# A change to a kernel

A Trainium2 kernel in raw Bass. Each change is traced through the code before it is run; then its result is given, and at the end why.

## The inputs

From the reference program:

~~~python
kernel_name = 'mk_gnn_resnorm_d4_gnn_r32_20a787'
~~~

The reference program's inputs, by name, type and shape:

~~~text
x: float32 [6250, 64]
src: int32 [100000]
dst: int32 [100000]
edge_attr_32: float32 [100000, 32]
edge_type_2: int32 [100000]
L0_gnn_relation_emb: float32 [2, 64]
L0_gnn_att_w: float32 [128, 1]
L0_gnn_att_b: float32 [1]
L0_gnn_W_w: float32 [64, 64]
L0_gnn_W_b: float32 [64]
L1_gnn_W_std: float32 [64, 64]
L1_gnn_a_src_std: float32 [64]
L1_gnn_a_dst_std: float32 [64]
L1_gnn_b_std: float32 [64]
L1_gnn_W_skip: float32 [128, 64]
L1_gnn_a_src_skip: float32 [64]
L1_gnn_a_dst_skip: float32 [64]
L1_gnn_b_skip: float32 [64]
L2_gnn_Wq: float32 [64, 64]
L2_gnn_bq: float32 [64]
L2_gnn_Wk: float32 [64, 64]
L2_gnn_bk: float32 [64]
L2_gnn_Wf: float32 [64, 64]
L2_gnn_bf: float32 [64]
L3_gnn_Wq: float32 [3, 64, 64]
L3_gnn_Wk: float32 [3, 64, 64]
L3_gnn_Wv: float32 [3, 64, 64]
L3_gnn_Wo: float32 [3, 64, 64]
L3_gnn_We: float32 [3, 32, 4]
L3_gnn_Wem: float32 [3, 160, 32]
L3_gnn_bem: float32 [3, 32]
L3_gnn_gn: float32 [3, 64]
L3_gnn_bn: float32 [3, 64]
L3_gnn_ge: float32 [3, 32]
L3_gnn_be: float32 [3, 32]
~~~

## The kernel

This version passes the check below. Parts that the changes do not touch are left out, as marked.

~~~python
from contextlib import ExitStack, contextmanager
import math
import numpy as np
import concourse.bass as bass
from concourse import mybir
F32 = mybir.dt.float32
I32 = mybir.dt.int32
BF16 = mybir.dt.bfloat16
F32R = mybir.dt.float32r
ALU = mybir.AluOpType
ACT = mybir.ActivationFunctionType
AX = mybir.AxisListType
P = 128
N, E, D, DE, NH = 6250, 100000, 64, 32, 4
C = -(-N // P)
NP = P * C
K = 28
CHUNKS = 28
KT = K * CHUNKS
# ... lines 20 to 22 left out
REP = 4
# ... lines 24 to 27 left out
class Link:
    def __init__(self, eng, sem, base=0):
        self.eng, self.sem, self.base, self.n = eng, sem, base, 0
    def __call__(self, ins):
        self.n += 1
        ins.then_inc(self.sem, 1)
        self.eng.wait_ge(self.sem, self.base + self.n)
# ... lines 35 to 71 left out
    def signals(self, names, pairs="", prefix=""):
# ... lines 73 to 75 left out
    def sbuf(self, name, shape, dtype=F32):
        return self.ctx.enter_context(scratch(self.nc, name, shape, dtype))
# ... lines 78 to 106 left out
def bc(ap, n):
    return ap.unsqueeze(len(ap.shape)).to_broadcast([*ap.shape, n])
def mid(ap, n):
    return ap.unsqueeze(1).to_broadcast([ap.shape[0], n, ap.shape[1]])
def flat(ap):
    return ap.rearrange("p a b -> p (a b)")
MASK_ROWS = 16
PE_COLS = 8
ADDED = K - PE_COLS
# ... lines 116 to 118 left out
COLUMN_RING = 2
NG = 7
KEY_W = KT // NG
# ... lines 122 to 132 left out
    return (work, later), (halves, dict(pairs=[P, 2, ADDED, P], hot_pe=[P, PE_COLS, P], heads=[P, 2, PE_COLS, D]))
# ... lines 134 to 137 left out
        halves, pairs = ph.shared("hots", *hots)
        later.update(pairs)
        later["b_rows"] = ph.sbuf("b_rows", [P, 2, K, D])[:]
        first, keys = ph.shared("keys", dict(turn=[P, KT], turned=[P, NG, P]), dict(keys=[P, K, P]))
# ... lines 142 to 144 left out
        later.update(sc_neg=ph.sbuf("sc_neg", [P, CHUNKS, PE_COLS])[:], sc_c=ph.sbuf("sc_c", [P, CHUNKS, PE_COLS])[:],
                     sc_s=ph.sbuf("sc_s", [P, CHUNKS, PE_COLS])[:], sc_rel=ph.sbuf("sc_rel", [P, CHUNKS, PE_COLS])[:])
        banks = ph.psum("banks", [P, 8, 512])[:]
        g.key = ph.sbuf("key", [P, KT])
        g.ones = ph.sbuf("ones", [P, P])
        g.before, g.after = ph.sbuf("before", [P, P]), ph.sbuf("after", [P, P])
        ph.now = ph.block(drained=False)
# ... lines 152 to 159 left out
    b_rows, turn, turned, sc_neg, sc_c, sc_s, sc_rel = (later[n] for n in "b_rows turn turned sc_neg sc_c sc_s sc_rel".split())
# ... lines 161 to 174 left out
    zeros = ph.sbuf("zeros", [P, 1568])
# ... lines 176 to 241 left out
        gp.iota(kpos, [[1, KT]], base=0, channel_multiplier=KT).then_inc(s["pool_link"], 1)
# ... lines 243 to 249 left out
        link = Link(v, s["dve_link"])
# ... lines 251 to 310 left out
        for part, ids in enumerate((hi_f, lo_f)):
# ... lines 312 to 397 left out
    KG = [(k, k + 4) for k in range(0, ADDED, 4)]
# ... lines 399 to 405 left out
    b_rows, pairs, earlier, sums, prod, keys = (tiles[n] for n in "b_rows pairs earlier sums prod keys".split())
    found_d, member_c, member_s, xa, hot_pe, heads = (
        tiles[n] for n in "found_d member_c member_s xa hot_pe heads".split())
    sc_neg, sc_c, sc_s, sc_rel = (tiles[n] for n in "sc_neg sc_c sc_s sc_rel".split())
    b_f = ph.sbuf("b_f", [P, 2, D, K])
# ... lines 411 to 419 left out
    dot = ph.sbuf("dot", [P, C])
    prime = ph.sbuf("prime", [1, 2 * REP])
    found = ph.sbuf("found", [P, PE_COLS])
# ... lines 423 to 436 left out
    LINKS = 11
# ... lines 438 to 582 left out
        def add_column(q0, i, end=False):
# ... lines 584 to 617 left out
        act.sem_inc(s["b_turned"], 1)
# ... lines 619 to 696 left out
        gp.wait_ge(s["x_spread"], 16 * C)
GC = C // NG
# ... lines 699 to 708 stand in the diff
SET = C // SETS
RING = 6
# ... lines 711 to 717 stand in the diff
    R = D + 2 * H
    TW = {"gat": D + 2, "dot": 2 * D, "multi": 2 * D + DE if update else 2 * D}[kind]
    BW = {"gat": 1, "dot": D, "multi": D + DE if update else D}[kind]
    EW = DE if kind == "multi" else 1
    tiles = dict(b_f=[P, 2, BW, K], values=[P, 2, R, K], state=[P, K, R], e_rows=[P, 2, K, EW],
# ... lines 723 to 731 stand in the diff
    return dict(rows=[P, 2, K, TW]), tiles
class Picks:
    def __init__(self, nc, g, ph, kind, ahead, cols=None):
# ... lines 735 to 741 stand in the diff
            self.hot = ph.sbuf("hot", [P, 2, X // 2, SETS, P], F32R)
            self.pair = ph.sbuf("pair", [P, 2, SETS, KF, SET], F32R)
        else:
            self.hot = ph.sbuf("hot", [P, 2, X, SETS, P], F32R)
            self.pair = g.pair
# ... lines 747 to 753 stand in the diff
    act.wait_ge(pk.s["keys_loaded"], 16 * n)
    for j in range(SETS):
        last = nc.scalar.activation(pk.hot[:, place, :, j, :], pk.keys[:], ACT.Abs,
                                    bias=g.row[:, j * SET:j * SET + 1], scale=-1.0)
    last.then_inc(pk.s["hot_link"], 1)
def one_hots_end(nc, act, pk, n, place):
    X = pk.X
    act.wait_ge(pk.s["hot_link"], n)
    for i0, i1 in ((0, X // 2), (X // 2, X)):
        part = pk.hot[:, place, i0:i1].rearrange("p x s e -> p (x s e)")
        last = nc.scalar.activation(part, part, ACT.Relu, bias=1.0, scale=-1.0)
    last.then_inc(pk.s["hot_made"], 1)
def half_hots(nc, g, act, pk, n, m, first=False):
    if not first:
        act.wait_ge(pk.s["cols_done"], pk.X * (n - 2) + 2 * (m + 1))
    act.wait_ge(pk.s["keys_loaded"], 16 * n)
    for j in range(SETS):
        last = nc.scalar.activation(pk.hot[:, m, :, j, :], pk.keys[:, 2 * m:2 * m + 2, :], ACT.Abs,
                                    bias=g.row[:, j * SET:j * SET + 1], scale=-1.0)
# ... lines 773 to 778 stand in the diff
    link(nc.vector.tensor_scalar(heads.bitcast(I32), part.bitcast(I32), HIGH, None, ALU.bitwise_and))
    nc.vector.tensor_copy(pk.pair[:, 0, j].rearrange("p w c -> p c w"), heads)
    nc.vector.tensor_tensor(pk.pair[:, 1, j].rearrange("p w c -> p c w"), part, heads,
                            ALU.subtract).then_inc(pk.s["pairs_made"], 1)
    v.wait_ge(pk.s["pairs_made"], j + 1)
# ... lines 784 to 786 left out
def edges(nc, g, ph, banks, rows, tiles, ready, kind, pk=None, a=None, update=False, clear=None, ahead=0, cols=None):
    H = NH if kind == "multi" else 1
    FZ = D + H
    R = FZ + H
# ... lines 791 to 795 left out
    BW = spread.shape[1]
    seed0 = D + 1 if kind == "gat" else 0
    states = g.d_e72 if kind == "multi" else g.d_e66
    multi = kind == "multi"
    EW = DE if multi else 1
    G4 = K // 4
    HALVES = ((0, 4), (4, G4))
    wide_rows = kind != "gat"
    MR = SPREAD_ROWS if wide_rows else 1
# ... lines 805 to 812 stand in the diff
        SCANS = [(f, min(f + FR, FZ), 0) for f in range(0, FZ, FR)]
    FA = SCANS[len(SCANS) // 2 - 1][1]
    X = pk.X if pk else 0
    EARLY = X // 2
    KG = K - X
    s = ph.signals("pool_steps sp_steps we_read state_init dve_link logits_done exps_done loaded e_turned e_copied "
# ... lines 819 to 833 stand in the diff
    given = ph.sbuf("given", [P, FZ])
    carry = ph.sbuf("carry", [P, D]) if kind != "gat" else None
# ... lines 836 to 839 left out
    stat = ph.sbuf("stat", [P, 2, K])
# ... lines 841 to 858 stand in the diff
    ps_eT, ps_em, ps_both, ps_same, ps_w, ps_keep = (
        banks[:, 0], banks[:, 1:3], banks[:, 1:4], banks[:, 5, 256:], banks[:, 5], banks[:, 6:8])
    if kind == "gat":
# ... lines 862 to 865 left out
    weights = ps_w[:, 0:H * K].rearrange("p (h k) -> p h k", k=K)
    keep_z = ps_w[:, H * K:2 * H * K].rearrange("p (h k) -> p h k", k=K)
# ... lines 868 to 876 stand in the diff
    block = ph.now
    def pairs(eng, body):
        with eng.Fori(0, LOOPS - 1 if X else LOOPS) as t:
            for b in range(2):
                body(t, b, True)
        if X:
            for b in range(2):
                body(LOOPS - 1, b, False)
    @block.sync
    def _(sp):
        if multi:
            sp.dma_start(w_cat[:], a["w_cat"]).then_inc(s["loaded"], 16)
            if not update:
# ... lines 890 to 896 stand in the diff
            sp.wait_ge(s["zeros_set"], 1)
        sp.wait_ge(ready["spread_done"], 16 * C)
        if update:
            sp.dma_start(em_rows[:, 0], edge_rows(g.d_em)[:, 0:K, :]).then_inc(s["em_loaded"][0], 16)
        for c in range(2):
            if c:
                sp.wait_ge(s["b_turned"], c)
            sp.dma_start(b_rows[:], edge_rows(spread)[:, c * K:c * K + K, :]).then_inc(s["b_loaded"], 16)
        def one(t, b, more):
            chunk = 2 * t + b
            cols = bass.ds(chunk * K, K)
            if multi:
# ... lines 909 to 911 left out
                sp.dma_start(e_rows[:, b], edge_rows(g.d_edge)[:, cols, :]).then_inc(s["e_loaded"][b], 16)
            sp.wait_ge(s["b_turned"], chunk + 2)
            sp.dma_start(b_rows[:], edge_rows_after(spread, 2 * K)[:, cols, :]).then_inc(s["b_loaded"], 16)
            if update:
                sp.sem_inc(s["sp_steps"], 1)
                sp.wait_ge(s["norm_filled"], chunk + 1)
# ... lines 918 to 924 stand in the diff
                    sp.wait_ge(picks["hot_made"], chunk + AH + 3)
                    sp.dma_start(keys, step_keys(g, X, chunk + AH + 4 + AT)).then_inc(picks["keys_loaded"], 16)
            if clear is not None:
                sp.dma_start(edge_rows(clear)[:, cols, :], mid(zeros[:], K)).then_inc(s["e_stored"][b], 16)
# ... lines 929 to 934 left out
        if update:
            sp.wait_ge(s["em_loaded"][0], 16 * (CHUNKS + 1))
# ... lines 937 to 940 left out
    def _(gp):
# ... lines 942 to 951 left out
        with gp.Fori(1 if X else 0, LOOPS) as t:
            for b in range(2):
                gather(t, b, KG)
        gp.wait_ge(ready["spread_done"], 16 * C)
# ... lines 956 to 978 stand in the diff
            act.wait_ge(s["em_copied"], chunk + 2)
            act.dma_start(edge_rows(g.d_em)[:, cols, :], em_out[:]).then_inc(s["em_stored"][0], 16)
        def turn_b(chunk, b):
# ... lines 982 to 988 stand in the diff
            if update:
                act.dma_start(prime[0:1, 2 + b:3 + b], g.d_x[0:1, 0:1]).then_inc(s["e_stored"][b], 16)
        if multi:
            act.dma_start(prime[0:1, 4:5], g.d_x[0:1, 0:1]).then_inc(s["em_stored"][0], 16)
        act.wait_ge(s["state_init"], 1)
        if wide_rows:
            widen_mask(0)
        for b in range(2):
# ... lines 997 to 1002 stand in the diff
            if dot and (more or b == 0):
                half_hots(nc, g, act, pk, chunk + 2, 1)
            if multi and not update:
                turn_e(chunk)
            if update:
# ... lines 1008 to 1010 left out
                nc.scalar.activation(sq[:], norm, ACT.Square).then_inc(s["squared"], 1)
# ... lines 1012 to 1015 left out
                act.dma_start(edge_rows(g.d_edge)[:, cols, :], e_rows[:, b]).then_inc(s["e_stored"][b], 16)
            if wide_rows:
                act.wait_ge(s["q_done"], chunk + 1)
# ... lines 1019 to 1025 stand in the diff
            if multi:
                nc.scalar.activation(keep_z[:, :, 1:], factors[:, 0, :, 1:], ACT.Exp)
            nc.scalar.activation(first_f[:], factors[:, 0, :, 0], ACT.Exp).then_inc(s["exps_done"], 1)
            for h in range(H):
                wide = nc.scalar.activation(keep[:, h * FR:(h + 1) * FR, 1:], mid(factors[:, 0, h, 1:], FR), ACT.Exp)
# ... lines 1031 to 1037 stand in the diff
            else:
                act.wait_ge(s["spread_done"], (PARTS + 1) * (chunk + 1) + 1)
            if update:
# ... lines 1041 to 1046 left out
            nc.scalar.copy(state[:, :, FA:], values[:, b, FA:, :].rearrange("p f k -> p k f")).then_inc(s["states_turned"], 1)
            act.wait_ge(s["states_turned"], chunk + 3)
# ... lines 1049 to 1054 stand in the diff
        act.wait_ge(s["stored"], 16 * (CHUNKS + 1))
        for b in range(2):
            if update:
                act.wait_ge(s["e_stored"][b], 16 * (LOOPS + 1))
        if multi:
            act.wait_ge(s["em_stored"][0], 16 * (CHUNKS + 1))
    @block.tensor
    def _(pe):
        def columns(n, place, first=False):
            pe.wait_ge(picks["hot_made"], n)
            for i in range(X):
                users = [x for x in range(X) if bank_of[x] == bank_of[i]]
                if i > users[0]:
                    pe.wait_ge(picks["cols_taken"], X * (n - 1) + users[0] + 1)
                elif not first:
                    pe.wait_ge(picks["cols_taken"], X * (n - 2) + users[-1] + 1)
                for j in range(SETS):
                    for part in range(2):
                        mm = nc.tensor.matmul(ps_cols[i], hot[:, place, i, j, :], flat(g.pair[:, part, j]),
                                              start=(j, part) == (0, 0), stop=(j, part) == (SETS - 1, 1))
                mm.then_inc(picks["cols_done"], 1)
        def wide_columns(n, first=False):
            for i in range(X):
                pe.wait_ge(picks["hot_made"], 2 * (n - 1) + i // 2 + 1)
                if not first or i >= 2:
                    pe.wait_ge(picks["cols_taken"], X * (n - 1) + i - 1)
                for h in range(2):
                    for j in range(SETS):
                        for part in range(2):
                            mm = nc.tensor.matmul(ps_cols[i][:, h], hot[:, i // 2, i % 2, j, :],
# ... lines 1085 to 1091 stand in the diff
                for b in range(2):
                    wide_columns(2 * t + b + 2)
            wide_columns(CHUNKS)
            pe.wait_ge(picks["cols_taken"], X * CHUNKS)
        elif X:
            pe.wait_ge(picks["pairs_made"], SETS)
# ... lines 1098 to 1103 left out
        def join_tails():
            pe.wait_ge(s["tails_wide"], 1)
            if multi:
                pe.wait_ge(s["em_copied"], CHUNKS + 1)
            nc.tensor.transpose(ps_t[0:FZ, 0:P], g.tail[:, 0:FZ], g.ident[:])
            nc.tensor.transpose(ps_t[0:FZ, P:2 * P], wide[:], g.ident[:]).then_inc(s["tails_turned"], 1)
            pe.wait_ge(s["tails_joined"], 1)
            nc.tensor.transpose(ps_b[:, 0:FZ], sm[:, 0:P], g.ident[0:FZ, 0:FZ])
            nc.tensor.transpose(ps_b[:, FZ:2 * FZ], mx[:, 0:P], g.ident[0:FZ, 0:FZ]).then_inc(s["tails_given"], 1)
        if not multi:
            join_tails()
# ... lines 1115 to 1123 stand in the diff
                mm.then_inc(s["e_turned"], 1)
        def sums(chunk, b, round_):
            pe.wait_ge(s["em_copied"], chunk + 1)
# ... lines 1127 to 1131 left out
            for i, (q0, q1) in enumerate(HALVES):
                mm = nc.tensor.matmul(ps_em[:, i, 0:(q1 - q0) * P], g.ident[:], em_rows[:, 0, 4 * q0:4 * q1, :],
                                      start=False, stop=False)
            mm.then_inc(s["norm_filled"], 1)
            pe.wait_ge(s["gathered"][b], 16 * KG * (round_ + 1))
            for i, (q0, q1) in enumerate(HALVES):
# ... lines 1138 to 1143 stand in the diff
                if update:
                    sums(chunk, b, t)
                    pe.wait_ge(s["e_ready"][b], t + 1)
                else:
                    pe.wait_ge(s["e_loaded"][b], 16 * (t + 1))
                turn(chunk, b)
                pe.wait_ge(s["em_copied"], chunk + 1)
                for i, q0, q1 in THIRDS:
                    for q in range(q0, q1):
                        if q % 4 == 0:
                            pe.wait_ge(s["e_copied"], 2 * chunk + q // 4 + 1)
                        mm = nc.tensor.matmul(ps_both[:, i, (q - q0) * (16 + P):(q - q0 + 1) * (16 + P)], e_T[:, q, :], w_cat[:],
# ... lines 1156 to 1162 stand in the diff
            if i == 0:
                link(nc.vector.tensor_tensor(member[:], mid(g.iota[:, 0:SET], X),
                                             bc(g.in_set[:, n + AT - 1, PICKED - X:], SET), ALU.is_equal))
            v.wait_ge(picks["cols_done"], X * (n - 1) + i + 1)
            nc.vector.tensor_tensor(found.rearrange("p (h w) c -> p h w c", h=2),
                                    ps_cols[i].rearrange("p h (w c) -> p h w c", c=SET),
                                    member[:, i].unsqueeze(1).unsqueeze(1).to_broadcast([P, 2, HALF, SET]),
# ... lines 1170 to 1175 stand in the diff
                                             ALU.is_equal))
            for i in range(i0, i1):
                v.wait_ge(picks["cols_done"], X * (n - 1) + i + 1)
                nc.vector.tensor_tensor(found[:, i - i0], ps_cols[i].rearrange("p (w c) -> p w c", c=SET),
                                        mid(member[:, i], TW), ALU.mult).then_inc(picks["cols_taken"], 1)
            v.wait_ge(picks["cols_taken"], X * (n - 1) + i1)
# ... lines 1182 to 1185 left out
            v.sem_inc(s["rows_used"][b], 1)
        if dot:
# ... lines 1188 to 1194 stand in the diff
            nc.vector.memset(zeros[:], 0.0).then_inc(s["zeros_set"], 1)
        nc.vector.memset(maxima[:], -BIG)
        nc.vector.memset(values[:, 1], 0.0)
# ... lines 1198 to 1205 left out
        v.sem_inc(s["em_copied"], 1)
# ... lines 1207 to 1209 left out
        def spread_value(chunk, b, start, before):
            v.wait_ge(s["b_turned"], chunk + 1)
            first = b_f[:, b, :, 0]
# ... lines 1213 to 1215 left out
            part = flat(b_f[:, b])
# ... lines 1217 to 1226 left out
        def spread_q(b, i):
            for f0 in range(0, HEAD_ROWS, MR):
                last = nc.vector.tensor_tensor_scan(ps_q[:, f0 * K:(f0 + MR) * K], ps_same[:, 0:MR * K],
# ... lines 1230 to 1237 left out
        def first_em(chunk, b, before):
            v.wait_ge(s["b_turned"], chunk + 1)
            first = b_f[:, b, D:, 0]
            nc.vector.scalar_tensor_tensor(first, before, g.same[:, bass.ds(chunk * K, 1)], first,
                                           ALU.mult, ALU.add).then_inc(s["em_first"], 1)
        def spread_em(chunk, b):
            v.wait_ge(s["em_first"], chunk + 1)
            v.wait_ge(s["mask_ready"], chunk + 1)
            for f0 in range(D, BW, MR):
# ... lines 1247 to 1253 stand in the diff
                take(n, 0, at, 0, EARLY, link)
                take(n, 0, at, EARLY, X, link)
            take(AH + 1, 0, KG, 0, EARLY, link)
            v.wait_ge(ready["spread_done"], 16 * C)
            v.wait_ge(ready["seeded"], 16)
        if wide_rows:
            nc.vector.tensor_copy(carry[:], g.seed[:, 0:D]).then_inc(s["carried"], 1)
        else:
            spread_value(0, 0, 0, g.seed[:, seed0:seed0 + BW])
# ... lines 1263 to 1269 stand in the diff
            link = Link(v, s["dve_link"], chunk * LINKS)
            G, B, V = rows[:, b], b_f[:, b].rearrange("p f k -> p k f"), values[:, b]
# ... lines 1272 to 1280 left out
            v.wait_ge(s["gathered"][b], 16 * (KG * (t + 1) - (X * AH if X and b == 0 else 0)))
# ... lines 1282 to 1327 left out
            if multi:
                v.wait_ge(s["we_ready"], chunk + 1)
# ... lines 1330 to 1332 left out
            for h in range(H):
                last = nc.vector.tensor_tensor_scan(maxima[:, h, 1:], cut_c, logits[:, h], maxima[:, h, 0:1],
# ... lines 1335 to 1337 left out
            link(nc.vector.tensor_tensor(factors[:, 0], maxima[:, :, 0:K], mid(cut_c, H), ALU.add))
            nc.vector.tensor_tensor(factors[:, 0], factors[:, 0], maxima[:, :, 1:], ALU.subtract).then_inc(s["logits_done"], 1)
            v.wait_ge(s["logits_done"], chunk + 1)
# ... lines 1341 to 1347 stand in the diff
            nc.vector.tensor_tensor(V[:, 0:D, :].rearrange("p (h d) k -> p h d k", h=H),
                                    G[:, :, v0:v0 + D].rearrange("p k (h d) -> p h d k", h=H),
                                    weights.unsqueeze(2).to_broadcast([P, H, HF, K]),
# ... lines 1351 to 1356 stand in the diff
            nc.vector.tensor_tensor(given[:, 0:D].rearrange("p (h d) -> p h d", h=H),
                                    before[:, 0:D].rearrange("p (h d) -> p h d", h=H),
# ... lines 1359 to 1366 left out
            for f0, f1, m in SCANS:
                last = nc.vector.tensor_tensor_scan(flat(V[:, f0:f1, :]), flat(keep[:, m:m + f1 - f0, :]),
                                                    flat(V[:, f0:f1, :]), 0.0, ALU.mult, ALU.add)
                if f1 == FA:
                    last.then_inc(s["states_half"], 1)
            last.then_inc(s["states_done"], 1)
            v.wait_ge(s["states_done"], chunk + 1)
# ... lines 1374 to 1380 stand in the diff
        nc.vector.memset(mx[:, 0:1], -BIG)
        nc.vector.memset(sm[:, 0:1], 0.0)
        nc.vector.tensor_copy(g.tail[:, 0:R], values[:, 1, :, K - 1])
        widen_maxima(nc, wide, values[:, 1, FZ:R, K - 1], D, H).then_inc(s["tails_wide"], 1)
        link = Link(v, s["join_link"])
# ... lines 1386 to 1397 left out
PART_BUFS = 2
TURNS = ((0, 4), (4, GC))
assert C == NG * GC and GC <= 8
def node_tiles(kind, width=D, extra=False, w_o=None, out_w=0, out=None, lent=False, **_):
    R = D + 2 * (NH if kind == "multi" else 1)
    summing = kind == "sum"
    tiles = dict(agg=[P, C, D], part=[P, PART_BUFS if summing else 1, 2, REP, GC * D if summing else 1],
                 st=[P, C, 1 if summing else R], own=[P, 1 if summing else GC, D], tmp=[P, GC, D + 2])
    if lent:
        tiles.update(tmp=[P, GC, KF], out=[P, C, out_w - KF], kf=[P, KF_RING, GC, KF])
# ... lines 1408 to 1413 left out
def nodes(nc, g, ph, banks, turned, tiles, kind, rows=None, bias=None, gelu=False, renew=False, w_o=None, h_norm=None, copy=None,
# ... lines 1415 to 1417 left out
    H = NH if kind == "multi" else 1
    FZ = D + H
    R = FZ + H
    states = g.d_e72 if kind == "multi" else g.d_e66
    gat, multi, summing = kind == "gat", kind == "multi", kind == "sum"
# ... lines 1423 to 1447 left out
    part, st, own, heads = (tiles[n] for n in "part st own tmp".split())
# ... lines 1449 to 1456 left out
    gs = ph.sbuf("gs", [P, 2, D])
# ... lines 1458 to 1521 left out
    def _(v):
        link = Link(v, s["dve_link"])
# ... lines 1524 to 1583 left out
        def normalise(j, n=0):
# ... lines 1585 to 1606 left out
            last = nc.vector.tensor_tensor(target, target, bc(stat[:, 1], D), ALU.mult)
            if multi and n == 0:
                link(last)
                link(nc.vector.tensor_tensor(target, target, mid(gs[:, 0], GC), ALU.mult))
                last = nc.vector.tensor_tensor(target, target, mid(gs[:, 1], GC), ALU.add)
# ... lines 1612 to 1615 left out
        def split(j):
            v.wait_ge(s["result_copied"], NB * (j + 1))
            part = kf[:, j % KF_RING] if lent else g.proj[:, slice(*groups[j]), :]
            split_set(nc, g, v, pk, j, heads, part)
        late = 1 if norm else 0
        finish(0)
        for j in range(NG):
            if mix and j + 1 < NG:
                finish(j + 1)
            if norm:
                for n in range(norms):
# ... lines 1627 to 1633 stand in the diff
                split(j)
    def turned_rows(step, j):
        return (agg, agg_T, D) if step == "mix" else (rows, rows_T, width)
    @block.scalar
    def _(act):
        if not summing:
# ... lines 1640 to 1645 stand in the diff
                return
            one_hots(nc, g, act, pk, 1, 1, True)
# ... lines 1648 to 1650 left out
        def functions(j):
            cols = slice(*groups[j])
            if gat:
                act.wait_ge(s["shifted"], j + 1)
                nc.scalar.activation(flat(share[:]), flat(share[:]), ACT.Exp).then_inc(s["exp_done"], 1)
# ... lines 1656 to 1661 left out
        def copy_turned(step, j):
            _, turned_T, w = turned_rows(step, j)
# ... lines 1664 to 1760 left out
    return dict(s, copied=NB * NG)
def layer(nc, g, node, edge=None):
    with phase(nc) as ph:
        turned, rows = ph.shared("turned", *[f for f, _ in (node_tiles(**node), edge_tiles(**edge) if edge else ({}, {}))])
# ... lines 1765 to 1771 stand in the diff
class Graph:
    pass
def build(nc, a, out):
    g = Graph()
    with ExitStack() as ctx:
# ... lines 1777 to 1782 left out
        g.ident, g.iota = sb("ident", [P, P]), sb("iota", [P, P])
        g.pcol = sb("pcol", [P, 1])
        g.row = sb("row", [P, C])
        g.same, g.cut = sb("same", [P, KT + 2 * K]), sb("cut", [P, KT])
        g.src = sb("src", [P, KT + 2 * K], I32)
        g.in_set = sb("in_set", [P, STEPS, PICKED])
# ... lines 1789 to 1792 left out
        g.seed, g.tail = sb("seed", [P, 96]), sb("tail", [P, 72])
# ... lines 1794 to 1800 left out
        g.d_q64, g.d_q96 = dram("d_q64", [NP, 64]), dram("d_q96", [NP, 96])
# ... lines 1802 to 1806 left out
        def w_edges(i):
            return {k: a[k][i] for k in ("w_cat", "e_norm")}
        with scratch(nc, "proj", [P, C, D + 2]) as proj:
          g.proj = proj
          with scratch(nc, "pair", [P, 2, SETS, D + 2, SET], F32R) as pair:
            g.pair = pair
            gat = dict(out=proj, out_w=D + 2, from_sbuf=True, tables=[(g.d_t66, 0, D + 2)],
# ... lines 1814 to 1818 left out
            layer(nc, g, dict(kind="gat", rows=g.xh, bias=a["b_std"], gelu=True, width=2 * D,
                              **dict(gat, weights=g.gat_w[:, 0, :])), dict(kind="gat", clear=g.d_b96, ahead=2))
# ... lines 1821 to 1829 stand in the diff
                              spread=(g.d_b96, 160, 256), seed=(g.d_q96, 96)),
                  dict(kind="multi", a=w_edges(i + 1), update=True))
        layer(nc, g, dict(kind="multi", w_o=a["w_o"][2], h_norm=a["h_norm"][2], store=out))
# ... lines 1833 to 1861 left out
    l3_w0 = np.zeros((D + 1, 192), f)
# ... lines 1863 to 1894 left out
~~~

## The check

Each version is built for the chip and then run in the instruction-level simulator with its race detector on. The run must end, and the outputs must be finite and agree with the reference within bounds. A version can fail by a data race, a semaphore race, a deadlock, NaN or inf, wrong values, a read of memory that it has not written, or a refusal by the build. The simulator fills memory that was never written with NaN and refuses most reads of bytes that still belong to an earlier tile. The race detector takes semaphore waits and drains, with what follows from them, as order. Queue order serves between TensorE's matmuls and transposes, except in the row-tile case below; on another engine it does not order a compute instruction's write after an earlier compute instruction's read, whatever the distance. It also counts as data races, when nothing orders them, two engines on one PSUM bank and 32-partition quadrant, reads included; two matmuls from different row tiles of one tiling mode into one bank and quadrant; and two Pool instructions in which different Q7 cores both read or both write the same 16 partitions, the cores being counted from each operand's start partition. A wait on an engine's compute instruction covers its earlier compute instructions. Most reads of SBUF or PSUM bytes last written under another tensor's name are refused, padding included.

## Change 1, to the kernel above

~~~diff
--- before.py
+++ after.py
@@ -699,10 +699,12 @@
 GROUPS = [(j * GC, (j + 1) * GC) for j in range(NG)]
 COLS = {"gat": 8, "dot": 4}
 FIRST_COLS = 7
+MULTI_COLS = 3
 PICKED = max(COLS.values())
 HALF = D
 KF = 2 * D
 KF_RING = 3
+HOT_RING = 2
 AHEAD = 2
 STEPS = AHEAD + CHUNKS
 SETS = 7
@@ -711,7 +713,7 @@
 KEYS = (STEPS + 1) * PICKED
 KEY_TURNS = [(r, min(r + P, KEYS)) for r in range(0, KEYS, P)]
 assert SETS * SET == C
-def edge_tiles(kind, update=False, clear=None, **_):
+def edge_tiles(kind, update=False, clear=None, cols=None, **_):
     X = COLS.get(kind, 0)
     multi_kind = kind == "multi"
     H = NH if multi_kind else 1
@@ -723,9 +725,12 @@
                  e_T=[P, K // 4 if kind == "multi" else 1, P], sq=[P, K, EW],
                  zeros=[P, 96])
     tiles.update(mx=[D + H, P + 1], sm=[D + H, P + 1], fac=[D + H, 2, P])
-    if kind == "multi":
+    if cols and multi_kind:
+        del tiles["sq"], tiles["zeros"]
+        tiles.update(em_out=[P, K, EW], prod=[P, K, D])
+    elif kind == "multi":
         tiles.update(em_rows=[P, 1, K, EW], em_out=[P, K, EW])
-    if kind != "dot":
+    if kind != "dot" and not (cols and multi_kind):
         tiles.update(b_rows=[P, K, BW], prod=[P, K, D if multi_kind else 1])
     if kind == "gat":
         tiles.update(found=[P, X // 2, TW, SET])
@@ -735,7 +740,14 @@
         X = self.X = cols or COLS[kind]
         self.ahead, self.first = ahead, AHEAD - ahead
         self.wide = kind == "dot"
+        self.ring = kind == "multi"
         self.s = ph.signals("hot_link hot_made keys_loaded cols_done cols_taken pair_link pairs_made", prefix="pick_")
+        if self.ring:
+            self.keys = g.h[:, K:K + 2 * X, :].rearrange("p (x a) e -> p x a e", a=2)
+            self.member = g.h[:, K + 2 * X:K + 3 * X, 0:SET]
+            self.hot = ph.sbuf("hot", [P, HOT_RING, SETS, P], F32R)
+            self.pair = ph.sbuf("pair", [P, 2, SETS, KF, SET], F32R)
+            return
         self.keys = ph.sbuf("keys", [P, X, P])
         self.member = ph.sbuf("member", [P, X, SET])
         if self.wide:
@@ -747,7 +759,10 @@
 def step_keys(g, X, step):
     return g.d_key[bass.ds(((step - 1) * PICKED + PICKED - X) * P, X * P)].partition_broadcast(P)
 def load_first_keys(nc, g, sp, pk):
-    sp.dma_start(pk.keys[:], step_keys(g, pk.X, pk.first + 1)).then_inc(pk.s["keys_loaded"], 16)
+    keys = step_keys(g, pk.X, pk.first + 1)
+    if pk.ring:
+        keys = keys.rearrange("p (x a e) -> p x a e", a=2, e=P // 2)
+    sp.dma_start(pk.keys[:], keys).then_inc(pk.s["keys_loaded"], 16)
 def one_hots(nc, g, act, pk, n, place, first=False):
     if not first:
         act.wait_ge(pk.s["cols_done"], pk.X * (n - 2))
@@ -773,6 +788,18 @@
     last.then_inc(pk.s["hot_link"], 1)
     act.wait_ge(pk.s["hot_link"], 2 * (n - 1) + m + 1)
     part = pk.hot[:, m].rearrange("p x s e -> p (x s e)")
+    nc.scalar.activation(part, part, ACT.Relu, bias=1.0, scale=-1.0).then_inc(pk.s["hot_made"], 1)
+def column_hot(nc, g, act, pk, n, i, slot, first=False):
+    q = pk.X * (n - 1) + i
+    if not first:
+        act.wait_ge(pk.s["cols_done"], 2 * (q - 1))
+    act.wait_ge(pk.s["keys_loaded"], 16 * n)
+    for j in range(SETS):
+        last = nc.scalar.activation(pk.hot[:, slot, j, :].rearrange("p (a e) -> p a e", a=2), pk.keys[:, i], ACT.Abs,
+                                    bias=g.row[:, j * SET:j * SET + 1], scale=-1.0)
+    last.then_inc(pk.s["hot_link"], 1)
+    act.wait_ge(pk.s["hot_link"], q + 1)
+    part = pk.hot[:, slot].rearrange("p s e -> p (s e)")
     nc.scalar.activation(part, part, ACT.Relu, bias=1.0, scale=-1.0).then_inc(pk.s["hot_made"], 1)
 def split_set(nc, g, v, pk, j, heads, part):
     link = Link(v, pk.s["pair_link"], j)
@@ -805,8 +832,9 @@
     PARTS = 1
     HEAD_ROWS = D // NH
     HF = D // H
+    ring = multi and pk is not None
     if multi:
-        FR = HF // 2
+        FR = HF // 4 if ring else HF // 2
         SCANS = [(h * HF + f, h * HF + f + FR, h * FR) for h in range(H) for f in range(0, HF, FR)]
     else:
         FR = FZ // 2 + 1 if wide_rows else FZ // 4 + 1
@@ -819,15 +847,19 @@
                    "we_product we_ready em_copied norm_filled pre_ready gelu_done centred squared var_ready rooted tail_saved "
                    "b_loaded b_turned spread_done mask_ready q_first q_done carried em_first em_spread factors_wide states_done states_turned zeros_set "
                    "states_half tails_wide tails_turned join_link tails_shifted tails_exp tails_joined tails_given stored "
-                   "first_link",
+                   "first_link h_kept",
                    "idx_ready e_loaded gathered rows_used e_ready e_stored em_loaded em_stored", "edge_")
     rows = rows["rows"]
-    b_f, values, state, e_rows, e_T, sq, zeros = (tiles[n] for n in "b_f values state e_rows e_T sq zeros".split())
+    b_f, values, state, e_rows, e_T = (tiles[n] for n in "b_f values state e_rows e_T".split())
+    sq, zeros = (None, None) if ring else (tiles["sq"], tiles["zeros"])
     dot = kind == "dot"
     if dot:
         b_rows = g.h[:, 0:K, :]
         lent = views(flat(g.proj[:]), dict(prod=[P, K, D], found=[P, KF, SET]))
         prod, found = lent["prod"], lent["found"]
+    elif ring:
+        b_rows, prod = g.h[:, 0:K, :], tiles["prod"]
+        found = flat(prod)[:, 0:HALF * SET].rearrange("p (w c) -> p w c", c=SET)
     else:
         b_rows, prod = tiles["b_rows"], tiles["prod"]
     idx = ph.sbuf("idx", [P, 2, K], I32)
@@ -841,18 +873,20 @@
     if multi:
         w_cat = ph.sbuf("w_cat", [P, 16 + P])
         we_rows = ph.sbuf("we_rows", [P, K, NH])
-        gs = ph.sbuf("gs", [P, 2, DE])
+        gs = ph.sbuf("gs", [P, 2, DE]) if update else None
     prime = ph.sbuf("prime", [1, 5])
     wide = ph.sbuf("tail_maxima", [P, FZ])
     mx, sm, fac = (tiles[n] for n in "mx sm fac".split())
     if X:
         picks, keys, hot, member = pk.s, pk.keys[:], pk.hot, pk.member
-        if not dot:
+        if kind == "gat":
             found = tiles["found"]
         HB = 2 if dot else 1
         AH, AT = pk.ahead, pk.first
         if dot:
             ps_cols = [banks[:, 2 * (i % 2):2 * (i % 2) + 2, 0:SET * HALF] for i in range(X)]
+        elif ring:
+            ps_half = [banks[:, i, 0:SET * HALF] for i in (3, 7)]
         else:
             bank_of = [i if i < RING else i - RING // 2 - 1 for i in range(X)]
             ps_cols = [banks[:, i, 0:SET * TW] for i in bank_of]
@@ -868,9 +902,13 @@
     keep = flat(ps_keep)[:, 0:(H * FR if multi else FR) * K].rearrange("p (f k) -> p f k", k=K)
     ps_t, ps_b = banks[:, 3, 0:2 * P], banks[:, 3, 2 * P:2 * P + 2 * FZ]
     THIRDS = [(i, q, min(q + 3, G4)) for i, q in enumerate(range(0, G4, 3))]
+    PARTS_E = [(q, min(q + 3, G4)) for q in range(0, G4, 3)] if ring else HALVES
+    NE = len(PARTS_E)
+    ps_logits = banks[:, 0, 3 * P:3 * P + 16 * G4]
     def product(i, q0, q1):
         return ps_both[:, i, 0:(q1 - q0) * (16 + P)].rearrange("p (q x) -> p q x", x=16 + P)
-    em_rows, em_out = (tiles[n] for n in ("em_rows", "em_out")) if multi else (None, None)
+    em_rows = tiles["em_rows"] if multi and not ring else None
+    em_out = tiles["em_out"] if multi else None
     norm = ps_em.rearrange("p a x -> p (a x)")[:, 0:K * DE].rearrange("p (k f) -> p k f", f=DE)
     def e_columns(b, q):
         return e_rows[:, b, 4 * q:4 * q + 4, :].rearrange("p k f -> p (k f)")
@@ -890,7 +928,11 @@
                 sp.dma_start(g.d_em[EP:EP + K, :], g.d_edge[0:K, :]).then_inc(s["em_stored"][1], 16)
             if update:
                 sp.dma_start(gs[:], a["e_norm"].partition_broadcast(P)).then_inc(s["loaded"], 16)
-        for n in range(2, 2 if not X else 3 if dot else AH + 4):
+        if ring:
+            sp.wait_ge(picks["hot_made"], X)
+            sp.dma_start(keys, step_keys(g, X, 2 + AT).rearrange("p (x a e) -> p x a e", a=2, e=P // 2)
+                         ).then_inc(picks["keys_loaded"], 16)
+        for n in range(2, 2 if not X or ring else 3 if dot else AH + 4):
             sp.wait_ge(picks["hot_made"], HB * (n - 1))
             sp.dma_start(keys, step_keys(g, X, n + AT)).then_inc(picks["keys_loaded"], 16)
         if clear is not None:
@@ -918,7 +960,11 @@
                 sp.dma_start(em_rows[:, 0], edge_rows_after(g.d_em, K)[:, cols, :]).then_inc(s["em_loaded"][0], 16)
             if X and more:
                 sp.sem_inc(s["sp_steps"], 1)
-                if dot:
+                if ring:
+                    sp.wait_ge(picks["hot_made"], X * (chunk + 2))
+                    sp.dma_start(keys, step_keys(g, X, chunk + 3 + AT).rearrange("p (x a e) -> p x a e", a=2, e=P // 2)
+                                 ).then_inc(picks["keys_loaded"], 16)
+                elif dot:
                     sp.wait_ge(picks["hot_made"], 2 * (chunk + 2))
                     sp.dma_start(keys, step_keys(g, X, chunk + 3 + AT)).then_inc(picks["keys_loaded"], 16)
                 else:
@@ -956,23 +1002,33 @@
         gp.wait_ge(ready["seeded"], 16)
         gp.wait_ge(s["gathered"][0], 16 * (KG * LOOPS - (X * AH if X else 0)))
         gp.wait_ge(s["gathered"][1], 16 * KG * LOOPS)
+        if ring:
+            gp.wait_ge(s["b_turned"], CHUNKS + 2)
+            gp.wait_ge(picks["cols_taken"], 2 * X * CHUNKS)
+            nc.gpsimd.tensor_copy(g.h, g.x).then_inc(s["h_kept"], 1)
+            gp.wait_ge(s["h_kept"], 1)
     @block.scalar
     def _(act):
         def turn_e(n):
-            for half, (q0, q1) in enumerate(HALVES):
-                act.wait_ge(s["e_turned"], 2 * n + half + 1)
+            for part, (q0, q1) in enumerate(PARTS_E):
+                act.wait_ge(s["e_turned"], NE * n + part + 1)
                 nc.scalar.copy(flat(e_T[:, q0:q1, :]), ps_eT[:, 0:(q1 - q0) * P]).then_inc(s["e_copied"], 1)
         def widen_mask(start):
             nc.scalar.copy(same_w[:, :, 1:], mid(g.same[:, bass.ds(start + 1, K - 1)], MR)).then_inc(s["mask_ready"], 1)
         def copy_logits(chunk):
             act.wait_ge(s["we_product"], chunk + 1)
+            if ring:
+                nc.scalar.copy(flat(we_rows[:]), ps_logits).then_inc(s["we_ready"], 1)
+                return
             for i, q0, q1 in THIRDS:
                 cp = nc.scalar.copy(we_rows[:, 4 * q0:4 * q1, :].rearrange("p (q k) h -> p q (k h)", k=4),
                                     product(i, q0, q1)[:, :, 0:16])
             cp.then_inc(s["we_ready"], 1)
         def save_product(chunk, cols):
             act.wait_ge(s["em_stored"][0], 16 * (chunk + 1))
-            for i, q0, q1 in THIRDS:
+            for i, (q0, q1) in enumerate(HALVES if ring else ()):
+                cp = nc.scalar.copy(flat(em_out[:, 4 * q0:4 * q1, :]), ps_em[:, i, 0:(q1 - q0) * P])
+            for i, q0, q1 in THIRDS if not ring else ():
                 cp = nc.scalar.copy(em_out[:, 4 * q0:4 * q1, :].rearrange("p (q k) f -> p q k f", k=4),
                                     product(i, q0, q1)[:, :, 16:].rearrange("p q (k f) -> p q k f", k=4))
             cp.then_inc(s["em_copied"], 1)
@@ -982,7 +1038,7 @@
             act.wait_ge(s["b_loaded"], 16 * (chunk + 1))
             nc.scalar.copy(b_f[:, b], b_rows[:].rearrange("p k f -> p f k")).then_inc(s["b_turned"], 1)
         act.dma_start(prime[0:1, 0:1], g.d_x[0:1, 0:1]).then_inc(s["stored"], 16)
-        for n in range(2, AH + 3 if X and not dot else 2):
+        for n in range(2, AH + 3 if X and kind == "gat" else 2):
             one_hots(nc, g, act, pk, n, n % 2, n == 2)
             one_hots_end(nc, act, pk, n, n % 2)
         for b in range(2):
@@ -997,6 +1053,9 @@
             turn_b(b, b)
         if dot:
             half_hots(nc, g, act, pk, 2, 0)
+        if ring:
+            for q in range(HOT_RING, X + HOT_RING):
+                column_hot(nc, g, act, pk, q // X + 1, q % X, q % HOT_RING)
         def one(t, b, more):
             chunk = 2 * t + b
             cols = bass.ds(chunk * K, K)
@@ -1019,7 +1078,7 @@
                 widen_mask((chunk + 1) * K)
             if multi:
                 copy_logits(chunk)
-            if X and not dot and more:
+            if kind == "gat" and more:
                 one_hots(nc, g, act, pk, chunk + AH + 3, (b + AH + 1) % 2)
             act.wait_ge(s["logits_done"], chunk + 1)
             nc.scalar.activation(weights, factors[:, 1], ACT.Exp)
@@ -1031,7 +1090,10 @@
             wide.then_inc(s["factors_wide"], 1)
             if multi:
                 save_product(chunk, cols)
-            if X and not dot and more:
+            if ring and (more or b == 0):
+                for i in range(HOT_RING, X):
+                    column_hot(nc, g, act, pk, chunk + 2, i, (X * (b + 1) + i) % HOT_RING)
+            if kind == "gat" and more:
                 one_hots_end(nc, act, pk, chunk + AH + 3, (b + AH + 1) % 2)
             if wide_rows:
                 act.wait_ge(s["q_done"], chunk + 1)
@@ -1049,6 +1111,9 @@
             act.dma_start(edge_rows(states)[:, cols, :], state[:]).then_inc(s["stored"], 16)
             if dot and more:
                 half_hots(nc, g, act, pk, chunk + 3, 0)
+            if ring and more:
+                for i in range(HOT_RING):
+                    column_hot(nc, g, act, pk, chunk + 3, i, (X * (b + 2) + i) % HOT_RING)
         pairs(act, one)
         act.wait_ge(s["tails_shifted"], 1)
         nc.scalar.activation(flat(fac[:]), flat(fac[:]), ACT.Exp).then_inc(s["tails_exp"], 1)
@@ -1085,7 +1150,23 @@
                                                   flat(pk.pair[:, part, j, h * HALF:(h + 1) * HALF, :]),
                                                   start=(j, part) == (0, 0), stop=(j, part) == (SETS - 1, 1))
                 mm.then_inc(picks["cols_done"], 1)
-        if dot:
+        def ring_columns(n, b, first=False):
+            for i in range(X):
+                q = X * (n - 1) + i
+                pe.wait_ge(picks["hot_made"], q + 1)
+                for h in range(2):
+                    if not first or i:
+                        pe.wait_ge(picks["cols_taken"], 2 * (q - 1) + h + 1)
+                    for j in range(SETS):
+                        for part in range(2):
+                            mm = nc.tensor.matmul(ps_half[h], hot[:, (X * b + i) % HOT_RING, j, :],
+                                                  flat(pk.pair[:, part, j, h * HALF:(h + 1) * HALF, :]),
+                                                  start=(j, part) == (0, 0), stop=(j, part) == (SETS - 1, 1))
+                    mm.then_inc(picks["cols_done"], 1)
+        if ring:
+            pe.wait_ge(picks["pairs_made"], SETS)
+            ring_columns(1, 0, True)
+        elif dot:
             pe.wait_ge(picks["pairs_made"], SETS)
             wide_columns(1, True)
             with pe.Fori(0, LOOPS - 1) as t:
@@ -1115,9 +1196,9 @@
             return
         pe.wait_ge(s["loaded"], 16 * (2 if update else 1))
         def turn(n, b):
-            for half, (q0, q1) in enumerate(HALVES):
-                if half:
-                    pe.wait_ge(s["e_copied"], 2 * n + 1)
+            for part, (q0, q1) in enumerate(PARTS_E):
+                if part:
+                    pe.wait_ge(s["e_copied"], NE * n + part)
                 for q in range(q0, q1):
                     mm = nc.tensor.transpose(ps_eT[:, (q - q0) * P:(q - q0 + 1) * P],
                                              e_columns(b, q), g.ident[:])
@@ -1138,6 +1219,27 @@
                 mm = nc.tensor.matmul(ps_em[:, i, 0:(q1 - q0) * P], g.ident[:], rows[:, b, 4 * q0:4 * q1, 0:DE],
                                       start=False, stop=True)
             mm.then_inc(s["pre_ready"], 1)
+        def with_picks(t, b, more):
+            chunk = 2 * t + b
+            pe.wait_ge(s["e_loaded"][b], 16 * (t + 1))
+            turn(chunk, b)
+            pe.wait_ge(s["em_copied"], chunk + 1)
+            for i, (q0, q1) in enumerate(HALVES):
+                for q in range(q0, q1):
+                    if q % 3 == 0:
+                        pe.wait_ge(s["e_copied"], NE * chunk + q // 3 + 1)
+                    nc.tensor.matmul(ps_em[:, i, (q - q0) * P:(q - q0 + 1) * P], e_T[:, q, :], w_cat[:, 16:],
+                                     start=True, stop=True)
+                    mm = nc.tensor.matmul(ps_logits[:, 16 * q:16 * q + 16], e_T[:, q, :], w_cat[:, 0:16],
+                                          start=True, stop=True)
+            mm.then_inc(s["we_product"], 1)
+            if more or b == 0:
+                ring_columns(chunk + 2, b + 1)
+        if ring:
+            pairs(pe, with_picks)
+            pe.wait_ge(picks["cols_taken"], 2 * X * CHUNKS)
+            join_tails()
+            return
         with pe.Fori(0, LOOPS) as t:
             for b in range(2):
                 chunk = 2 * t + b
@@ -1156,7 +1258,7 @@
                                               start=True, stop=True)
                 mm.then_inc(s["we_product"], 1)
         join_tails()
-    LINKS = {"gat": 6, "dot": 12, "multi": 17 if update else 11}[kind] + (1 + X if dot else 3 if X else 0)
+    LINKS = {"gat": 6, "dot": 12, "multi": 17 if update else 11}[kind] + (1 + X if dot else 1 + 2 * X if ring else 3 if X else 0)
     @block.vector
     def _(v):
         def wide_take(n, buf, i, link):
@@ -1170,6 +1272,17 @@
                                     ALU.mult).then_inc(picks["cols_taken"], 1)
             v.wait_ge(picks["cols_taken"], X * (n - 1) + i + 1)
             link(nc.vector.tensor_reduce(rows[:, buf, KG + i, :], found, AX.X, ALU.add))
+        def ring_take(n, buf, i, link):
+            q = X * (n - 1) + i
+            if i == 0:
+                link(nc.vector.tensor_tensor(member, mid(g.iota[:, 0:SET], X),
+                                             bc(g.in_set[:, n + AT - 1, PICKED - X:], SET), ALU.is_equal))
+            for h in range(2):
+                v.wait_ge(picks["cols_done"], 2 * q + h + 1)
+                nc.vector.tensor_tensor(found, ps_half[h].rearrange("p (w c) -> p w c", c=SET),
+                                        mid(member[:, i], HALF), ALU.mult).then_inc(picks["cols_taken"], 1)
+                v.wait_ge(picks["cols_taken"], 2 * q + h + 1)
+                link(nc.vector.tensor_reduce(rows[:, buf, KG + i, h * HALF:(h + 1) * HALF], found, AX.X, ALU.add))
         def take(n, buf, at, i0, i1, link):
             if i0 == 0:
                 link(nc.vector.tensor_tensor(member[:], mid(g.iota[:, 0:SET], X), bc(g.in_set[:, n + AT - 1, PICKED - X:], SET),
@@ -1188,7 +1301,11 @@
             link = Link(v, s["first_link"])
             for i in range(X):
                 wide_take(1, 0, i, link)
-        if not X or dot:
+        if ring:
+            link = Link(v, s["first_link"])
+            for i in range(X):
+                ring_take(1, 0, i, link)
+        if not X or dot or ring:
             v.wait_ge(ready["spread_done"], 16 * C)
             v.wait_ge(ready["seeded"], 16)
         if clear is not None:
@@ -1247,7 +1364,7 @@
                 part = flat(b_f[:, b, f0:f0 + MR, :])
                 last = nc.vector.tensor_tensor_scan(part, ps_same[:, 0:MR * K], part, 0.0, ALU.mult, ALU.add)
             last.then_inc(s["em_spread"], 1)
-        if X and not dot:
+        if kind == "gat":
             link = Link(v, s["first_link"])
             for n in range(1, AH + 1):
                 at = KG - X * (AH + 1 - n)
@@ -1263,7 +1380,7 @@
         if update:
             first_em(0, 0, g.seed[:, D:BW])
             spread_em(0, 0)
-        if X and not dot:
+        if kind == "gat":
             take(AH + 1, 0, KG, EARLY, X, link)
         def one(t, b, more):
             chunk = 2 * t + b
@@ -1341,7 +1458,9 @@
             v.wait_ge(s["states_turned"], chunk + 1)
             nc.vector.tensor_copy(V[:, FZ:R, :], maxima[:, :, 1:])
             nc.vector.tensor_copy(maxima[:, :, 0:1], maxima[:, :, K:K + 1])
-            if X and not dot and (more or b == 0):
+            if ring and (more or b == 0):
+                ring_take(chunk + 2, 1 - b, 0, link)
+            if kind == "gat" and (more or b == 0):
                 take(chunk + AH + 2, 1 - b, KG, 0, EARLY, link)
             v.wait_ge(s["exps_done"], chunk + 1)
             nc.vector.tensor_copy(V[:, D:FZ, :], weights)
@@ -1351,6 +1470,8 @@
                                     ALU.mult).then_inc(s["rows_used"][b], 1)
             if dot and (more or b == 0):
                 wide_take(chunk + 2, 1 - b, 1, link)
+            if ring and (more or b == 0):
+                ring_take(chunk + 2, 1 - b, 1, link)
             if update:
                 spread_em(chunk + 1, 1 - b)
             before = values[:, 1 - b, 0:FZ, K - 1]
@@ -1374,7 +1495,10 @@
             if dot and (more or b == 0):
                 wide_take(chunk + 2, 1 - b, 2, link)
                 wide_take(chunk + 2, 1 - b, 3, link)
-            elif X and (more or b == 0):
+            elif ring and (more or b == 0):
+                for i in range(2, X):
+                    ring_take(chunk + 2, 1 - b, i, link)
+            elif kind == "gat" and (more or b == 0):
                 take(chunk + AH + 2, 1 - b, KG, EARLY, X, link)
             assert link.n == LINKS or not more, (kind, update, link.n)
         pairs(v, one)
@@ -1627,7 +1751,7 @@
                     normalise(j, n)
             if not mix and j + 1 < NG:
                 finish(j + 1)
-            if pk is not None and gat and j >= late:
+            if pk is not None and not summing and j >= late:
                 split(j - late)
         if pk is not None:
             for j in range(0 if summing else NG - late, NG):
@@ -1640,6 +1764,10 @@
             act.wait_ge(s["scanned"], 1)
             nc.scalar.activation(flat(fac2[:]), flat(fac2[:]), ACT.Exp).then_inc(s["tails_exp"], 1)
         def first_hots():
+            if pk.ring:
+                for i in range(HOT_RING):
+                    column_hot(nc, g, act, pk, 1, i, i, True)
+                return
             if pk.wide:
                 for m in range(2):
                     half_hots(nc, g, act, pk, 1, m, True)
@@ -1765,7 +1893,8 @@
         wide, chunk = ph.shared("wide", *[f for _, f in (node_tiles(**node), edge_tiles(**edge) if edge else ({}, {}))])
         banks = ph.psum("banks", [P, 8, 512])[:]
         ph.now = ph.block()
-        pk = Picks(nc, g, ph, edge["kind"], edge["ahead"], edge.get("cols")) if edge and edge["kind"] in COLS else None
+        pk = Picks(nc, g, ph, edge["kind"], edge["ahead"], edge.get("cols")
+                   ) if edge and (edge["kind"] in COLS or "cols" in edge) else None
         ready = nodes(nc, g, ph, banks, turned, wide, pk=pk, **node)
         if edge:
             edges(nc, g, ph, banks, rows, chunk, ready, pk=pk, **edge)
@@ -1821,9 +1950,9 @@
           layer(nc, g, dict(kind="gat", rows=g.x, bias=a["b_skip"], renew=True, lent=True, weights=a["l2_w"], extra=True,
                             out_w=3 * D, tables=[(g.d_t128, 0, 2 * D), (g.d_q64, 2 * D, 3 * D)],
                             spread=(g.d_b64, 2 * D, 3 * D), seed=(g.d_q64, D)), dict(kind="dot", a=a, ahead=0))
-        layer(nc, g, dict(kind="dot", rows=g.x, copy=g.h, weights=a["l3_w0"], extra=True, out_w=192,
+        layer(nc, g, dict(kind="dot", rows=g.x, lent=True, weights=a["l3_w0"], extra=True, out_w=192,
                           tables=[(g.d_t128, 0, 128), (g.d_q64, 128, 192)], spread=(g.d_b64, 128, 192),
-                          seed=(g.d_q64, D)), dict(kind="multi", a=w_edges(0)))
+                          seed=(g.d_q64, D)), dict(kind="multi", a=w_edges(0), ahead=0, cols=MULTI_COLS))
         with nc.Fori(0, 2) as i:
             layer(nc, g, dict(kind="multi", rows=g.h, w_o=a["w_o"][i], h_norm=a["h_norm"][i], weights=a["l3_w"][i + 1],
                               extra=True, out_w=256, tables=[(g.d_t160, 0, 160), (g.d_q96, 160, 256)],
~~~

### Trace

1. Hunks in order.
- Constants: MULTI_COLS = 3, HOT_RING = 2.
- `edge_tiles`: for multi with cols it drops sq, zeros, em_rows and b_rows, and keeps em_out and prod.
- `Picks.ring`: keys and member become slices of g.h; hot [P,2,7,128] and pair [P,2,7,128,7] are new.
- `load_first_keys`: gains a ring view of the keys.
- `column_hot`: new; uses keys_loaded, cols_done, hot_link, hot_made.
- FR goes from HF // 2 to HF // 4 for ring; `h_kept` is a new semaphore; b_rows is g.h[:, 0:28], and found lies in prod.
- ps_half is banks 3 and 7; ps_logits is bank 0 columns 384 to 495; PARTS_E has three parts.
- SP: a preload of the second keys waiting on hot_made X, and a per-chunk reload.
- Pool: a final copy g.x to g.h.
- ACT: turn_e, copy_logits and save_product variants, with column_hot calls in the prelude and in the loop.
- PE: ring_columns, turn in three parts, with_picks.
- DVE: ring_take, LINKS, and the conditions on kind.
- Nodes: split for all non-summing kinds, and first_hots for ring.
- Layer and build: the new arguments; `copy=g.h` becomes `lent=True`.

2. Shapes. g.h[:, 28:34, :] viewed as x a e is [P,3,2,64], which holds 3 x 128 keys. member is rows 34 to 36, columns 0 to 6. b_rows takes rows 0 to 27 at width BW = 64 without update. The three regions are disjoint and end at row 37, below 49. ps_half is 7 x 64 = 448 fp32, which fits one 512-column bank.

3. DVE link count. Does `link.n == LINKS` hold for ring? The base is 11 and the addition is 1 + 2*3 = 7. ring_take i = 0 links once for member and twice for the halves; i = 1 and i = 2 link twice each. That is 7, so the assertion is met on the added part.

4. Slot parity. q = 3(n-1)+i. In the loop with n = chunk+2, q = 6t + 3(b+1) + i, so q % 2 equals `(X * (b + 1) + i) % HOT_RING`. For n = chunk+3 it is `(X * (b + 2) + i)`, again equal. On the PE, `ring_columns(chunk + 2, b + 1)` reads slot (3(b+1)+i) % 2, the same slot. Reuse of a slot waits `cols_done >= 2 * (q - 1)`, which is both halves of column q-2. This part is right.

5. keep with FR = 16 // 4 = 4 is 4*4*28 = 448 columns, starting at bank 6. It stays inside bank 6, so ps_half in bank 7 does not share with it. ps_t and ps_b in bank 3 are written only by join_tails, after `cols_taken` 2*3*28 = 168. The definition of ps_q is left out, so its bank is not settled here.

6. Startup of the ring: who raises hot_made to 3? The increments to `hot_made` are in column_hot, one per call.
- In the node part, first_hots runs `for i in range(HOT_RING): column_hot(nc, g, act, pk, 1, i, i, True)`. That is two calls, so hot_made = 2.
- The third, q = 2, comes from the ACT prelude: `for q in range(HOT_RING, X + HOT_RING): column_hot(..., q // X + 1, q % X, ...)`, so q = 2 is step 1, column 2.

SP, in the edge block, runs `if ring: sp.wait_ge(picks["hot_made"], X)`, which waits for 3. Could ACT reach q = 2 while SP sits there?

7. ACT order before that point. The prelude is: the prime DMA, `state_init`, `widen_mask(0)`, then `for b in range(2):` with `turn_b(b, b)`, and only then `if ring: for q in ...`. turn_b begins with `act.wait_ge(s["b_loaded"], 16 * (chunk + 1))`, so ACT needs b_loaded 16 and then 32 before making q = 2.

8. Who raises b_loaded? SP alone, in the printed lines: `sp.dma_start(b_rows[:], edge_rows(spread)[:, c * K:c * K + K, :]).then_inc(s["b_loaded"], 16)` in `for c in range(2)`, and again inside `one`. On SP that loop stands after the ring wait, after the clear test, and after `sp.wait_ge(ready["spread_done"], 16 * C)`. SP therefore issues no b_rows DMA until hot_made reaches 3.

The prime DMAs increment stored, e_stored and em_stored, not b_loaded, so none of them frees ACT.

9. Does anything else break the ring of waits? ACT waits b_loaded >= 16, held by SP; SP waits hot_made >= 3, held by ACT's column_hot q = 2, which comes later on ACT's in-order stream. The dot variant escapes: it waits `HB * (n - 1)` = 2, and its first_hots makes both halves (m = 0 and 1) in the node part. The gat variant waits 1 for n = 2, which first_hots' single one_hots gives. The ring variant waits for 3 with only 2 made beforehand. Lines 1648 to 1650 are left out, but the printed ring branch of first_hots returns after HOT_RING calls. The cycle closes on every schedule. PE also stops, in `ring_columns(1, 0, True)` at i = 2 on `hot_made >= 3`; DVE stops in ring_take at i = 2 on cols_done 5.

10. Bank 0 in with_picks. The last part of `turn` (q = 6) writes ps_eT columns 0 to 127, and ACT copies it after e_turned 3n+3. PE continues: at q = 0 it waits e_copied 3n+1, already met, and writes ps_logits in bank 0. Only q = 6 waits 3n+3. em_copied >= chunk+1 comes from the previous chunk's save_product, which precedes this turn_e on ACT. So PE writes bank 0 for q = 0 to 5 while ACT may read bank 0. The Trainium skill's PSUM page says a TensorE write and a ScalarE read of one bank and quadrant collide even at disjoint columns. This is a second fault, but it needs `e_loaded` from SP's loop and turn_e from ACT's loop, both behind the stop of step 9.

11. The per-chunk key reload on SP: chunk 0 waits hot_made 6, which ACT gives with q = 5 in chunk 0. Chunk 25, the last with more, follows the same rule. No further cycle shows there.

12. Pool's closing copy of g.x to g.h waits b_turned 30 and cols_taken 168, so the b_rows reads by ACT and the member reads by DVE are behind it. It closes, though it would not be reached.

13. Space: pair is 50,176 bytes and hot 7,168 per partition; this layer stands outside the proj and pair scratches, and sq, zeros, em_rows and b_rows go away. The total cannot be formed.

14. Weighing. The wait of SP on hot_made 3 against ACT's wait on b_loaded is certain and is met at the start of the first multi edge phase. The bank 0 conflict lies behind it. The forecast is that the run stops with SP, ACT, PE and DVE waiting on one another.

Verdict before the run: it deadlocks (chance of passing: 3 in 100).

### Result

The version deadlocked.

~~~text
DeadlockException: Deadlock detected!
simulate(): machine quiescent with 10 timeline(s) still parked — deadlock:
  Core 0: PE waits for ACT, ACT waits for DVE, DVE waits for PE.
  The program has branches, so an instruction said to be still to come may never run.
  Core 0: PE is stuck at I-14935 (EventSemaphore, just before kernel.py:1162): pick_hot_made (Sem166) is 2 and must be >= 3. ACT I-14530 (Activation, kernel.py:803) would add 1, but comes 11 instructions after I-14515, where ACT is stuck; 9 more instructions would add to it.
  Core 0: ACT is stuck at I-14515 (TensorCopy, kernel.py:1017): edge_state_init (Sem209) is 0 and must be >= 1. DVE I-15490 (Memset, kernel.py:1319) would add 1, but comes 10 instructions after I-15475, where DVE is stuck.
  Core 0: DVE is stuck at I-15475 (TensorTensor, kernel.py:1282): pick_cols_done (Sem168) is 4 and must be >= 5. PE I-14949 (Matmult, kernel.py:1162) would add 1, but comes 14 instructions after I-14935, where PE is stuck; 19 more instructions would add to it.
  Core 0: SP is stuck at I-14088 (DMACopy, kernel.py:933): pick_hot_made (Sem166) is 2 and must be >= 3. ACT I-145
~~~

## Trying a fix

Steps 6 to 9 found the late third one-hot: PE has pick_hot_made 2 of 3. ACT stops earlier than step 7 says, on edge_state_init 0, behind DVE's pick_cols_done 4 of 5. SP's line is cut. Column 2 must precede both waits; step 10's bank 0 conflict is mended too.

~~~diff
--- before.py
+++ after.py
@@ -1039,4 +1039,7 @@
             nc.scalar.copy(b_f[:, b], b_rows[:].rearrange("p k f -> p f k")).then_inc(s["b_turned"], 1)
         act.dma_start(prime[0:1, 0:1], g.d_x[0:1, 0:1]).then_inc(s["stored"], 16)
+        if ring:
+            for i in range(HOT_RING, X):
+                column_hot(nc, g, act, pk, 1, i, i % HOT_RING)
         for n in range(2, AH + 3 if X and kind == "gat" else 2):
             one_hots(nc, g, act, pk, n, n % 2, n == 2)
@@ -1055,5 +1058,5 @@
             half_hots(nc, g, act, pk, 2, 0)
         if ring:
-            for q in range(HOT_RING, X + HOT_RING):
+            for q in range(X, X + HOT_RING):
                 column_hot(nc, g, act, pk, q // X + 1, q % X, q % HOT_RING)
         def one(t, b, more):
@@ -1227,6 +1230,6 @@
             for i, (q0, q1) in enumerate(HALVES):
                 for q in range(q0, q1):
-                    if q % 3 == 0:
-                        pe.wait_ge(s["e_copied"], NE * chunk + q // 3 + 1)
+                    if q == 0:
+                        pe.wait_ge(s["e_copied"], NE * (chunk + 1))
                     nc.tensor.matmul(ps_em[:, i, (q - q0) * P:(q - q0 + 1) * P], e_T[:, q, :], w_cat[:, 16:],
                                      start=True, stop=True)
~~~

Column 2 now needs only keys_loaded 16 and cols_done 2, both available before state_init. It raises hot_made to 3 and frees PE, DVE and SP; columns q = 3 and 4 keep their slots and order. Waiting for all three e_copied counts keeps logits out of bank 0 during ACT's reads and closes no cycle. The remaining risks are the left-out bank of ps_q, the unseen initial writes, and the lifetime of g.h. A pass is likelier than not. Chance of passing: 72 in 100.

The patched version passed the check.

The pass confirms that making column 2 before `state_init` opens the cycle; the patched version was not run on a chip. It cures the deadlock and keeps the change. The wait for all three `e_copied` counts also removes the bank 0 overlap that step 10 found, but no run tested that hunk alone. It gives up starting the products while ACT copies the last part.

## Why change 1 failed

The deciding rule comes from the code: each engine's stream meets its waits in order, so work that another engine needs must not stand behind a wait which only that engine's progress past its own wait for that work, directly or through other engines, can free. Here PE needed the third one-hot from ACT, ACT waited for `state_init` from DVE, and DVE waited for `cols_done` 5 from PE. The Trainium skill's page on debugging hangs lists unsatisfiable semaphore waits as a cause of hangs, so a chip would hang too (not run). Before the change this phase had no columns to pick, and ACT's prelude owed no one-hot to PE.

The trace in hindsight. The forecast was right. Steps 6 to 9 decided it: two hots made early, the third issued too late on ACT. The cycle named first is not the reported one.

Step 9, "ACT waits b_loaded >= 16": ACT is parked earlier, at `state_init`, which step 7 listed without asking who raises it; DVE does, after `ring_take`. Step 14 repeats this pairing. The SP cycle is real in the code but would be met later on ACT. Step 9's stops of PE and DVE are confirmed.

Step 9 also says that gat's hot_made 1 comes from "first_hots' single one_hots": `one_hots` raises `hot_link`; `one_hots_end` raises `hot_made`, and no call of it is printed there; lines 1648 to 1650 are left out.

Step 10's bank 0 conflict was not reached; the patched version does not have it.

To carry over. When a ring is shorter than the columns of a step, find where on which engine's stream the columns beyond the ring are made, and check every wait ahead of that work on its stream against engines that wait for those columns, directly or through another engine.
